# A change to a kernel

A Trainium2 kernel in raw Bass. Each change is traced through the code before it is run; then its result is given, and at the end why.

## The inputs

From the reference program:

~~~python
kernel_name = 'mk_sandwich_d1_jaxref_r8_b0f2b5'
~~~

The reference program's inputs, by name, type and shape:

~~~text
L0_attn_x: float32 [8, 256, 256]
L0_attn_Wq: float32 [256, 256]
L0_attn_Wk: float32 [256, 64]
L0_attn_Wv: float32 [256, 64]
L0_attn_Wo: float32 [256, 256]
L0_attn_b_out: float32 [256]
L0_ffn_w_router: float32 [8, 256]
L0_ffn_wg: float32 [8, 640, 256]
L0_ffn_wu: float32 [8, 640, 256]
L0_ffn_wd: float32 [8, 256, 640]
L0_ffn_sg: float32 [2, 640, 256]
L0_ffn_su: float32 [2, 640, 256]
L0_ffn_sd: float32 [2, 256, 640]
~~~

## The kernel

This version passes the check below. Parts that the changes do not touch are left out, as marked.

~~~python
from contextlib import ExitStack
import concourse.bass as bass
from concourse import mybir
F32 = mybir.dt.float32
F32R = mybir.dt.float32r
BF16 = mybir.dt.bfloat16
U32 = mybir.dt.uint32
ALU = mybir.AluOpType
ACT = mybir.ActivationFunctionType
AXX = mybir.AxisListType.X
P = 128
NB = 8
NT = 16
# ... lines 14 to 27 left out
LAST = len(CHUNKS)
# ... lines 29 to 34 left out
START = -18
LAG = 16
EARLY = 55
JOIN = 64
# ... lines 39 to 60 stand in the diff
    return [c[0] for c in CHUNKS].index(q)
def narrow(c):
    return DENSE <= c < LAST and UNITS[sequence(c) - 1][1] == 1
def wide_of(c):
# ... lines 65 to 69 left out
def splits():
    at, first = [0], {}
# ... lines 72 to 76 left out
    for q in range(1, NK + 2):
        for m in range(IC):
            use = first.get((q, m), LAST + m)
            w = max([n for n in range(min(use, LAST)) if at[n] <= at[min(use, LAST)] - AHEAD] + [DENSE - 2])
# ... lines 81 to 83 left out
            out.setdefault(c, []).append((q, m))
    return out
def plan():
    out = []
# ... lines 88 to 94 stand in the diff
                for what, at in stages.items():
# ... lines 96 to 101 stand in the diff
        for o in ORDER.split():
            if o == "2" and 0 <= n < 64:
                out.append(("pass2", n))
            if o == "x" and 0 <= n < 64:
                out.append(("exp", n))
            if o == "a":
                out.extend(("early", k) for k in firsts)
            if o == "d":
                out.extend(("tops", k) for k in firsts)
            if o == "b":
                out.extend(("late", k) for k in firsts)
            if o == "l":
                out.extend(("lates", k) for k in firsts)
            if o == "w" and 0 <= n - 2 < 64:
                out.append(("weigh", n - 2))
            if o == "W" and 0 <= n - 2 < 64 and n % 2:
# ... lines 118 to 129 stand in the diff
                        out.append(("neg", k // 4, 0))
                        halves.append([k // 4, 1])
            if o in ("m1", "m2", "m3"):
                for h in halves[:1]:
                    if h[1] == int(o[1]):
                        out.append(("neg", h[0], h[1]))
# ... lines 136 to 154 left out
    for c in range(NC + 4):
# ... lines 156 to 191 left out
        if c < NC + 1:
# ... lines 193 to 195 left out
            out.extend(("o_stats", i) for i in done)
        elif c == NC + 1:
            for t in range(4):
                out.append(("last", LAST4 + t))
            out.extend(("finish", LAST4 + t) for t in range(4))
    return out
def banks(stages):
    use, after, lates, pair, count, ring, crossed = {}, {}, {}, {}, [0] * 8, [3, 4, 5, 6], 0
# ... lines 204 to 210 stand in the diff
            for m in range(n):
                ring.remove(b + m)
                ring.append(b + m)
            if n == 2:
# ... lines 215 to 229 left out
        elif s[0] in ("rank", "token", "xt", "cross"):
# ... lines 231 to 239 left out
class Waits:
    def __init__(self, eng):
        self.eng, self.known = eng, {}
    def wait_ge(self, sem, value):
        if value > self.known.get(sem, 0):
            self.eng.wait_ge(sem, value)
            self.known[sem] = value
def build(nc, x, xt, wqkv, wo, bout, wr, wsh, wa, wb, wc, rope, cf32, cbf, crf, out):
    ctx = ExitStack()
    with ctx:
        def sem(name):
            return ctx.enter_context(nc.semaphore(name))
        def sb(name, shape, dt, stack=ctx):
            return stack.enter_context(nc.sbuf_tensor(name, shape, dt))
        PS = ctx.enter_context(nc.psum_tensor("PS", [P, 4096], F32))
        def bank(b, lo=0, hi=512):
            return PS[:, 512 * b + lo:512 * b + hi]
# ... lines 257 to 268 left out
        CF = sb("CF", [P, 512], F32)
        identf = CF[:, 0:128]
# ... lines 271 to 277 left out
        CR = sb("CR", [P, 256], BF16)
        ES = sb("ES", [P, NT, NE], F32)
        CMB = sb("CMB", [P, NT, NE], F32)
# ... lines 281 to 288 stand in the diff
        BB = sb("BB", [1, 3, 256], BF16, behind)
        BR = sb("BR", [1, 2, 256], F32, behind)
        B3 = sb("B3", [P, 256], BF16, behind)
        ones3 = sb("ones3", [P, 128], BF16, behind)
        EW = sb("EW", [P, NT, 2 * NE], F32, behind)
        behind.close()
# ... lines 295 to 297 left out
        def ab(name, shape, dt):
            return sb(name, shape, dt, att)
        QC = ab("QC", [P, 2, 32, 64], BF16)
        KC = ab("KC", [P, 2, NG, 2, 64], BF16)
        WQ = ab("WQ", [P, 2, 384], F32)
        ROPE = ab("ROPE", [P, 2, 16], F32)
        mean = ab("mean", [P, P], F32)
        RQ = ab("RQ", [P, 2, 384], F32)
        RA = ab("RA", [P, 2, 320], F32)
        RB = ab("RB", [P, 2, 320], F32)
        RR = ab("RR", [P, 2, 320], F32)
# ... lines 309 to 317 stand in the diff
        NBF = ab("NBF", [P, 2, 48], BF16)
        PF = ab("PF", [P, 3, 1536], F32)
        CB = ab("CB", [P, 166], BF16)
# ... lines 321 to 330 left out
        early = ExitStack()
# ... lines 332 to 336 left out
        late = ExitStack()
# ... lines 338 to 342 left out
        SG = sb("SG", [P, 3, 128], F32)
# ... lines 344 to 364 left out
        WIDX = sb("WIDX", [P, NK], U32)
        XG = sb("XG", [P, 2, 2, 256], F32)
        XGH = sb("XGH", [P, 2, 512], F32R)
# ... lines 368 to 379 stand in the diff
        d_sh = [sem(f"d_sh{k}") for k in range(3)]
        d_xn, d_xg, d_ys = ([sem(f"{n}{k}") for k in range(2)] for n in ("d_xn", "d_xg", "d_ys"))
        d_yg = [sem(f"d_yg{i}") for i in range(NT)]
        picked = [sem(f"picked{k}") for k in range(2)]
        dn4, l_acc = sem("dn4"), sem("l_acc")
# ... lines 385 to 391 stand in the diff
        o_st, o_mv, o_ve, o_rs, o_n, o_y = (sem(n) for n in ("o_st", "o_mv", "o_ve", "o_rs", "o_n", "o_y"))
        r_a, r_r = sem("r_a"), sem("r_r")
        q_1, q_2, q_3, q_4 = (sem(f"q_{k}") for k in range(1, 5))
        k_1, k_2, k_3, k_4, k_5 = (sem(f"k_{k}") for k in range(1, 6))
        v_1 = sem("v_1")
        n_0, n_1, n_2, n_3 = (sem(f"n_{k}") for k in range(4))
        right0, top0, laid, n_m, scored, expd, pv, sums, zeroed, ev = (sem(n) for n in ("right0", "top0", "laid", "n_m", "scored", "expd", "pv", "sums", "zeroed", "ev"))
        wrs, w_hi, w_lo, h_hi, h_lo, dn, rt, x_hi, ymix = (
            sem(n) for n in ("wrs", "w_hi", "w_lo", "h_hi", "h_lo", "dn", "rt", "x_hi", "ymix"))
        silu, rs_, w_idx, lay = sem("silu"), sem("slots"), sem("w_idx"), sem("lay")
        stages = plan()
        use, after, lates = banks(stages)
# ... lines 404 to 410 stand in the diff
                    KC[:, T, :, :, :].rearrange("p h u (s d) -> p h u s d", d=8))
        def dense(c):
            return not DENSE <= c < LAST
        def both(c, src):
            n = wide_of(c)
            if narrow(c):
                o = src[:, 0:2 * n].rearrange("p (i m f) -> p i m f", m=2, f=128)
# ... lines 418 to 423 left out
        def mixed(e, c):
            if 0 <= c:
                b, k = use["up", c, 1] if dense(c) else use["up", c]
                e.wait_ge(free[b], k)
# ... lines 428 to 435 left out
        def read(e, key):
            if key in use:
                b, k = use[key]
                e.wait_ge(free[b], k)
        def made(e, key):
            if key in use:
                b, k = use[key]
                e.wait_ge(full[b], k)
        block = ctx.enter_context(nc.Block())
        @block.tensor
        def _(eng):
            e = Waits(eng)
            def mm(o, l, r, start, stop=True):
                return eng.matmul(o, l, r, start=start, stop=stop, skip_group_check=True)
            def take(key):
                b, k = use[key]
                e.wait_ge(free[b], k - 1)
                e.wait_ge(n_m, after.get(key, 0))
                return b
            def half_turn(key, src, idn):
                c = take(key)
                for k in range(2):
                    t = eng.transpose(bank(c, 128 * k, 128 * k + 128), src[:, 128 * k:128 * k + 128], idn)
                t.then_inc(full[c], 1)
# ... lines 460 to 464 left out
            def tops(k, c, a):
                for j in range(2):
                    at = 256 * j + 128 * a
                    t = mm(bank(c, at, at + 128), heads(k, a, 0, 128)[:, j, :], side(k, a, 0, 128), False)
                return t
            def turned(n):
# ... lines 471 to 477 left out
            def early(k):
# ... lines 479 to 485 left out
            def pass2(n):
                for a in range(2):
                    e.wait_ge(d_nm[a], 16 * (n // 4 + 1))
# ... lines 489 to 493 left out
                mm(v[:, 0, :, :], side(n, 0, 128, 256), heads(n, 0, 128, 256), True).then_inc(right0, 1)
# ... lines 495 to 497 left out
                mm(o[0], side(n, 0, 0, 128), heads(n, 0, 0, 256), True).then_inc(scored, 1)
                e.wait_ge(right0, n + 1)
                mm(v[:, 1, :, :], side(n, 1, 128, 256), heads(n, 1, 128, 256), False).then_inc(scored, 1)
# ... lines 501 to 503 left out
            def late(k):
                c, f0, f1, m = lates[k]
                cs = (c, c + 1)
                e.wait_ge(free[c], f0)
                e.wait_ge(free[c + 1], f1)
# ... lines 509 to 516 left out
            def weigh(n):
# ... lines 518 to 521 left out
                if m == 0:
                    e.wait_ge(ev, h)
                for kb in range(2):
                    for r in range(4):
                        j, a = r // 2, r % 2
# ... lines 527 to 533 stand in the diff
                q, ic, n = CHUNKS[c]
                hi, lo = WH[q % 2], WL[q % 2]
                if c < 2:
                    e.wait_ge(expd, 64)
                e.wait_ge(w_lo, IC * q + ic + n)
                if dense(c):
# ... lines 540 to 542 left out
                    for m in range(2):
                        o = bank(take(("up", c, m)))
                        k6 = 0
                        for k in range(2):
                            at = 768 * ic + 256 * k + 128 * m
# ... lines 548 to 552 left out
                        t.then_inc(full[use["up", c, m][0]], 1)
# ... lines 554 to 567 left out
                else:
                    for m in range(2):
                        o = bank(b, 256 * m, 256 * m + 256)
                        k6 = 0
                        for k in range(2):
                            at = 768 * ic + 256 * k + 128 * m
# ... lines 574 to 585 left out
            def down(c):
# ... lines 587 to 591 left out
                for k in range(parts):
                    b = 4 + k // 2 if dense(c) else 4 + q % 2
                    lies = 0 if narrow(c) else k % 2
                    at = 768 * (ic + k) + 512 if narrow(c) else 768 * ic + 512
# ... lines 596 to 623 left out
            def turn_block(k):
# ... lines 625 to 627 left out
                for q in range(n):
                    for h in range(2):
                        at = 128 * n * h + 128 * q
                        t = eng.transpose(bank(c, at, at + 128), XG[:, k % 2, q, 128 * h:128 * h + 128], identf)
                t.then_inc(full[c], 1)
            for s in stages:
                what, i = s[0], s[1]
                if what == "mean":
                    e.wait_ge(zero, 1)
                    e.wait_ge(d_wq, 16)
                    c = take(s)
                    for k in range(2):
                        t = mm(bank(c, 0, 384), mean[:, :], WQ[:, k, :], k == 0, k == 1)
                    t.then_inc(full[c], 1)
# ... lines 642 to 648 stand in the diff
                    t.then_inc(full[c], 1)
                elif what == "early":
                    early(i)
                elif what == "late":
                    late(i)
                elif what == "turn":
# ... lines 655 to 657 left out
                    for T in range(2):
                        t = eng.transpose(o[0:48, 128 * T:128 * T + 128], NBF[:, T, :], ident)
                    t.then_inc(full[c], 1)
                elif what == "pass2":
# ... lines 662 to 684 stand in the diff
                    half_turn(s, YY[:, i % 2, :], identf)
                elif what == "b_route":
                    read(e, ("b_turn2", i))
                    e.wait_ge(wrs, 2)
                    c = take(s)
                    for k in range(2):
                        for a in (XH, XL):
                            t = mm(bank(c, 0, 16), a[:, k, 128 * i:128 * i + 128], WRX[:, k, :, :].rearrange("p a e -> p (a e)"),
# ... lines 693 to 700 left out
                elif what == "ring" and s[1][0] == 6:
                    e.wait_ge(ev, 32)
# ... lines 703 to 709 left out
        def _(eng):
            e = Waits(eng)
            eng.dma_start(WQ[:, :, :], wqkv.rearrange("(k p) n -> p k n", p=P)).then_inc(d_wq, 16)
            eng.dma_start(CF[:, :], cf32).then_inc(d_cf, 16)
            def copy(o, i):
                return eng.activation(o, i, ACT.Copy)
# ... lines 716 to 722 stand in the diff
                    made(e, ("f_qkv", i))
                    e.wait_ge(f_rs, i + 1)
                    e.wait_ge(r_a, i - 1)
                    e.wait_ge(v_1, i - 1)
                    eng.activation(RQ[:, i % 2, :], bank(c, 0, 384), ACT.Copy, scale=RS[:, i:i + 1]).then_inc(free[c], 1)
                elif what == "k_first":
                    T, r, vb, v, R, Rt, Q, K = parts_of(i)
                    e.wait_ge(r_r, i + 1)
                    e.wait_ge(zero, 5)
                    e.wait_ge(d_k[T], 16 * (i // 2))
                    copy(K[:, :, 0, 1:6:2, :], R[:, 32:40, :].unsqueeze(2).broadcast_to([P, 8, 3, 8])).then_inc(k_1, 1)
                elif what == "k_third":
                    T, r, vb, v, R, Rt, Q, K = parts_of(i)
                    e.wait_ge(k_2, i + 1)
                    copy(K[:, :, 0, 2:5:2, :], Rt[:, 32:40, :].unsqueeze(2).broadcast_to([P, 8, 2, 8])).then_inc(k_3, 1)
                elif what == "k_twice":
                    T = i % 2
                    e.wait_ge(k_5, i + 1)
                    copy(KC[:, T, :, 1, 0:48], KC[:, T, :, 0, 0:48]).then_inc(k_4, 1)
                elif what == "turned":
                    made(e, ("turn", i))
                    for a in range(2):
                        e.wait_ge(d_nm[a], 16 * (i - 1))
                    copy(NMT[:, i % 2, :], bank(c, 0, 128).bitcast(BF16)[0:48, :]).then_inc(free[c], 1)
                elif what == "exp":
                    e.wait_ge(scored, 2 * i + 2)
                    e.wait_ge(pv, i - 2)
                    eng.activation(PF[:, i % 3, :], PS[:, 0:1536], ACT.Exp, scale=SCALE).then_inc(expd, 1)
# ... lines 751 to 762 stand in the diff
                    e.wait_ge(d_xn[i % 2], 16 * (i // 2))
                    copy(YY[:, i % 2, :], bank(c, 0, 256)).then_inc(b_y, 1)
                    eng.activation(bank(c, 0, 256), bank(c, 0, 256), ACT.Square, accum_out=BN[:, 16 + i, 0:1]).then_inc(free[c], 1)
                elif what == "b_norm2":
                    e.wait_ge(c_nb, i + 1)
                    eng.activation(YY[:, i % 2, :], X1[:, i, :], ACT.Identity, bias=BN[:, 16 + i, 1:2], scale=RS[:, 32 + i:33 + i]).then_inc(c_x2, 1)
                elif what == "b_high":
# ... lines 770 to 772 left out
                elif what == "b_kept":
                    made(e, ("b_route", i))
                    copy(EW[:, i, :], bank(c, 0, 16)).then_inc(free[c], 1)
                elif what == "split":
# ... lines 777 to 788 left out
                    copy(WH[q % 2][:, 768 * m:768 * m + 768], RAW[raw_of(q)][:, 768 * m:768 * m + 768]).then_inc(w_hi, 1)
                elif what == "up":
# ... lines 791 to 795 left out
                    eng.activation(ss, both(i, bank(b))[0], ACT.Silu).then_inc(free[b] if dense(i) else silu, 1)
                elif what == "hh":
                    n = wide_of(i)
                    e.wait_ge(dn, i - 3)
                    if narrow(i):
                        made(e, ("cross", i))
                        copy(HH[:, i % 4, 0:n], bank(use["cross", i][0], 0, n)).then_inc(h_hi, 1)
                    else:
                        mixed(e, i)
                        copy(HH[:, i % 4, 0:n], HF[:, i % 2, 0:n]).then_inc(h_hi, 1)
                elif what == "xt":
# ... lines 807 to 810 left out
                    copy(XGH[:, i % 2, 0:n], bank(c, 0, n)).then_inc(x_hi, 1)
                elif what == "down" and not dense(i) and ends(i):
# ... lines 813 to 818 left out
                    copy(YO[:, q % 2, 0:n, :].rearrange("p q d -> p (q d)"), bank(b, 0, 256 * n)).then_inc(free[b], 1)
# ... lines 820 to 825 left out
        def _(eng):
# ... lines 827 to 829 left out
            def rope_part(i):
                T, r, vb, v, R, Rt, Q, K = parts_of(i)
# ... lines 832 to 839 left out
                eng.tensor_tensor(rb[:, :, 1, :], qk[:, :, 0, :], S[:, :, 1, :], ALU.mult).then_inc(r_a, 1)
            def first(i):
                T, r, vb, v, R, Rt, Q, K = parts_of(i)
# ... lines 843 to 845 left out
                e.wait_ge(zero, 5)
                e.wait_ge(d_q[T], 16 * (i // 2))
                eng.tensor_copy(Q[:, :, 0:3, :], R[:, 0:32, :].unsqueeze(2).broadcast_to([P, 32, 3, 8])).then_inc(q_1, 1)
            def second(i):
                T, r, vb, v, R, Rt, Q, K = parts_of(i)
# ... lines 851 to 853 left out
                eng.tensor_tensor(Rt[:, 32:40, :], R[:, 32:40, :], K[:, :, 0, 1, :], ALU.subtract).then_inc(k_2, 1)
            def third(i):
                T, r, vb, v, R, Rt, Q, K = parts_of(i)
                e.wait_ge(q_2, i + 1)
                eng.tensor_copy(Q[:, :, 3:5, :], Rt[:, 0:32, :].unsqueeze(2).broadcast_to([P, 32, 2, 8])).then_inc(q_3, 1)
                e.wait_ge(q_3, i + 1)
                eng.tensor_tensor(Q[:, :, 5, :], Rt[:, 0:32, :], Q[:, :, 3, :], ALU.subtract).then_inc(q_4, 1)
            def fourth(i):
                T, r, vb, v, R, Rt, Q, K = parts_of(i)
                e.wait_ge(k_3, i + 1)
                eng.tensor_tensor(K[:, :, 0, 0, :], Rt[:, 32:40, :], K[:, :, 0, 2, :], ALU.subtract).then_inc(k_5, 1)
            def maxima(k, part):
# ... lines 866 to 868 left out
                if part == 0:
                    c = use["early", k][0]
                    made(e, ("early", k))
                    eng.tensor_reduce(o, bank(c).rearrange("p (h t) -> p h t", t=128), AXX, ALU.max, negate=True).then_inc(free[c], 1)
                else:
                    c = lates[k][0]
# ... lines 875 to 891 stand in the diff
                    src = BO if k == 2 else WO[:, k, :]
                    eng.bn_stats(BN[:, 48 + k, :], src[:, :]).then_inc(wo_s, 1)
                    e.wait_ge(wo_s, 2 * k + 1)
                    eng.bn_aggr(MV[:, 48 + k, :], BN[:, 48 + k, :]).then_inc(wo_s, 1)
                    e.wait_ge(wo_s, 2 * k + 2)
                    eng.tensor_scalar(src[:, :], src[:, :], MV[:, 48 + k, 0:1], None, ALU.subtract, ALU.bypass).then_inc(wo_c, 1)
# ... lines 898 to 913 left out
            def pick(part, k):
# ... lines 915 to 917 left out
                sg, s1, s2 = SG[:, 0, w], SG[:, 1, w], SG[:, 2, w]
# ... lines 919 to 947 left out
            def places():
# ... lines 949 to 951 left out
                eng.scalar_tensor_tensor(out=CUM[:, :, :], in0=BASE[:, :, :], scalar=1.0 / 256, in1=NBK[:, :, :], op0=ALU.mult, op1=ALU.add).then_inc(lay, 1)
                eng.tensor_scalar(BACK1[:, 0, :], NBK[:, 0, :], 256.0, None, ALU.mult, ALU.bypass)
                eng.tensor_scalar(BACK1[:, 1, :], BASE[:, 1, :], 0.5, None, ALU.mult, ALU.bypass).then_inc(lay, 1)
                eng.tensor_tensor(SL[:, :, :], rank, BASE[:, 0, :].unsqueeze(1).broadcast_to([P, NT, NE]), ALU.add)
                e.wait_ge(lay, 3)
                eng.tensor_scalar(FST[:, 0:1], CUM[:, 0, 7:8], 2.0, float(SUB - NE), ALU.mult, ALU.max).then_inc(lay, 1)
                eng.tensor_tensor(EQ[:, :, :], rank, BACK1[:, 0, :].unsqueeze(1).broadcast_to([P, NT, NE]), ALU.is_ge).then_inc(free[c], 1)
                eng.scalar_tensor_tensor(out=BACK1[:, 2, :], in0=CUM[:, 0, :], scalar=-256.0, in1=BACK1[:, 1, :], op0=ALU.mult, op1=ALU.add).then_inc(lay, 1)
                e.wait_ge(lay, 4)
                eng.tensor_scalar(FST[:, 1:2], FST[:, 0:1], 128.0, None, ALU.mult, ALU.bypass).then_inc(lay, 1)
# ... lines 962 to 971 left out
            def choose(k):
# ... lines 973 to 1030 left out
                elif k == 13:
                    eng.tensor_tensor(GE[:, :, :, :], units.rearrange("p (w k) -> p w k", w=2).unsqueeze(3).broadcast_to([P, 2, NK, NE]),
                                      CUM[:, :, :].unsqueeze(2).broadcast_to([P, 2, NK, NE]), ALU.is_ge)
                    eng.tensor_tensor(EQ[:, :, :], EQ[:, :, :], CMB[:, :, :], ALU.mult).then_inc(rt, 1)
# ... lines 1035 to 1037 left out
                    eng.scalar_tensor_tensor(out=EB[:, 0, :], in0=EB[:, 0, :], scalar=NE - 0.5, in1=EB[:, 0, :], op0=ALU.is_lt, op1=ALU.mult).then_inc(rs_, 1)
# ... lines 1039 to 1041 left out
                    eng.tensor_scalar(EB[:, 0, :], EB[:, 0, :], float(NE - 1), float(P), ALU.min, ALU.mult).then_inc(rs_, 1)
# ... lines 1043 to 1046 left out
                elif k == 20:
                    c = use["token", 0][0]
                    made(e, ("token", 0))
                    eng.tensor_copy(IDS[:, :], bank(c, 0, 2 * SUB)).then_inc(free[c], 1)
                    e.wait_ge(free[c], use["token", 0][1])
# ... lines 1052 to 1059 left out
            def up(c):
# ... lines 1061 to 1072 left out
                eng.tensor_tensor(hf, ss, both(c, bank(b))[1], ALU.mult).then_inc(free[b], 1)
            def combine(c):
                tg = (c if c < DENSE else c - LAST) // IC
                e.wait_ge(dn, c + 1)
                for q in range(4):
# ... lines 1078 to 1085 left out
                    if q % 2:
                        t.then_inc(free[b], 1)
            def mix(i):
                tg, q = i // 4, i % 4
                b, k = use["down", IC * tg, 4 + q // 2]
                e.wait_ge(free[b], k)
                e.wait_ge(rt, 23)
                e.wait_ge(d_yg[i], 32)
                for k in range(2):
                    e.wait_ge(ymix, 2 * i + k)
                    eng.scalar_tensor_tensor(out=ACC[:, i, :], in0=YG[:, i % (NT - 1), k, :], scalar=WAB[:, k, i:i + 1], in1=ACC[:, i, :],
                                             op0=ALU.mult, op1=ALU.add).then_inc(ymix, 1)
            for s in stages:
                what, i = s[0], s[1]
                if what == "mean":
                    c = use[s][0]
                    made(e, s)
# ... lines 1103 to 1109 stand in the diff
                    eng.bn_aggr(MV[:, i, :], BN[:, i, :]).then_inc(f_mv, 1)
                elif what == "f_rope":
                    rope_part(i)
                elif what == "f_first":
                    first(i)
                elif what == "f_second":
                    second(i)
                elif what == "f_third":
                    third(i)
                elif what == "f_fourth":
                    fourth(i)
                elif what == "tops":
# ... lines 1122 to 1129 stand in the diff
                    eng.scalar_tensor_tensor(out=X1[:, i, :], in0=YY[:, i % 2, :], scalar=RS[:, 16 + i:17 + i], in1=X1[:, i, :],
                                             op0=ALU.mult, op1=ALU.add).then_inc(b_x1, 1)
                elif what == "b_stats2":
                    e.wait_ge(b_x1, i + 1)
                    eng.bn_stats(BN[:, 32 + i, :], X1[:, i, :]).then_inc(c_st, 1)
                elif what == "b_dev2":
                    e.wait_ge(c_st, i + 1)
                    eng.bn_aggr(MV[:, 32 + i, :], BN[:, 32 + i, :]).then_inc(c_mv, 1)
                elif what == "b_low":
                    c, k = use["b_turn2", i]
                    e.wait_ge(c_xh, i + 1)
                    eng.tensor_tensor(XL[:, :, 128 * i:128 * i + 128], bank(c, 0, 256).rearrange("p (k t) -> p k t", k=2),
                                      XH[:, :, 128 * i:128 * i + 128].bitcast(F32), ALU.subtract).then_inc(free[c], 1)
# ... lines 1143 to 1155 left out
                elif what == "hl":
                    n = wide_of(i)
                    e.wait_ge(h_hi, i + 1)
                    if narrow(i):
                        c = use["cross", i][0]
                        eng.tensor_tensor(HL[:, i % 4, 0:n], bank(c, 0, n), HH[:, i % 4, 0:n].bitcast(F32), ALU.subtract).then_inc(free[c], 1)
                    else:
                        eng.tensor_tensor(HL[:, i % 4, 0:n], HF[:, i % 2, 0:n], HH[:, i % 4, 0:n].bitcast(F32), ALU.subtract).then_inc(h_lo, 1)
                elif what == "xt":
# ... lines 1165 to 1167 left out
                    eng.tensor_tensor(XGL[:, i % 2, 0:n], bank(c, 0, n), XGH[:, i % 2, 0:n].bitcast(F32), ALU.subtract).then_inc(free[c], 1)
# ... lines 1169 to 1173 left out
                elif what == "o_stats":
                    q = i % 4
                    b, k = use["down", LAST + IC * (i // 4), 4 + q // 2]
                    e.wait_ge(free[b], k)
# ... lines 1178 to 1200 left out
        def _(eng):
            e = Waits(eng)
            eng.memset(mean[:, :], 1.0 / 256).then_inc(zero, 1)
            eng.memset(mhalf[:, :], -0.5)
            eng.memset(QC[:, :, :, 48:64], 0.0).then_inc(zero, 1)
            eng.memset(KC[:, :, :, :, 48:64], 0.0).then_inc(zero, 1)
            e.wait_ge(zero, 3)
            eng.memset(KC[:, :, :, :, 48:51], 1.0)
            e.wait_ge(d_cb, 16)
            for T in range(2):
                own = slice(51 + 3 * T, 54 + 3 * T)
                eng.tensor_copy(QC[:, T, :, own], CB[:, 160:163].unsqueeze(1).broadcast_to([P, 32, 3]))
                t = eng.tensor_copy(KC[:, T, :, :, own], CB[:, 163:166].unsqueeze(1).unsqueeze(2).broadcast_to([P, NG, 2, 3]))
# ... lines 1214 to 1220 stand in the diff
            e.wait_ge(zero, 8)
            eng.memset(ones3[0:3, :], 1.0).then_inc(zero, 1)
            e.wait_ge(zero, 9)
            def deviation(i, ve, rs, k):
# ... lines 1225 to 1227 left out
            def neg(m, part):
                src = NM[:, m % 2, :, :].rearrange("p t (i a) -> p t a i", a=2)
                nb = NBF[:, :, :].rearrange("p t (a s i) -> p t a s i", a=2, s=3)
                nr = NR[:, :, :].rearrange("p t (a i) -> p t a i", a=2)
                if part == 0:
# ... lines 1233 to 1236 left out
                    eng.tensor_copy(nb[:, :, :, 0, :], src).then_inc(n_0, 1)
                elif part == 1:
                    e.wait_ge(n_0, m + 1)
                    eng.tensor_tensor(nr, src, nb[:, :, :, 0, :], ALU.subtract).then_inc(n_1, 1)
# ... lines 1241 to 1280 left out
            for s in stages:
# ... lines 1282 to 1289 left out
                elif what == "f_rope":
                    T, r, vb, v, R, Rt, Q, K = parts_of(i)
# ... lines 1292 to 1294 left out
                elif what == "b_dev":
                    read(e, ("b_out", i))
                    eng.tensor_scalar(VE[:, 16 + i:17 + i], BN[:, 16 + i, 0:1], 1.0 / 256, EPS, ALU.mult, ALU.add).then_inc(b_ve, 1)
                    e.wait_ge(b_ve, i + 1)
                    eng.tensor_tensor(RS[:, 16 + i:17 + i], VE[:, 16 + i:17 + i], mhalf[:, :], ALU.pow).then_inc(b_rs, 1)
                elif what == "b_dev2":
# ... lines 1301 to 1303 left out
                    eng.tensor_scalar(BN[:, 16 + i, 1:2], MV[:, 32 + i, 0:1], RS[:, 32 + i:33 + i], -1.0, ALU.mult, ALU.mult).then_inc(c_nb, 1)
# ... lines 1305 to 1326 left out
                    eng.tensor_tensor(X1[:, i, :], X1[:, i, :], ACC[:, i, :], ALU.add).then_inc(o_y, 1)
        @block.sync
        def _(eng):
# ... lines 1330 to 1339 stand in the diff
            eng.dma_start(CB[:, :].bitcast(mybir.dt.uint16), cbf).then_inc(d_cb, 16)
            load_xt(1)
            load_x(1)
            def constants():
                eng.dma_start(WO[:, :, :], wo.rearrange("(k p) n -> p k n", p=P)).then_inc(d_wo, 16)
# ... lines 1345 to 1352 left out
            for s in stages:
# ... lines 1354 to 1360 left out
                elif what == "k":
# ... lines 1362 to 1366 left out
                    if T and b < NB - 2:
                        load_xt(b + 2)
                        load_x(b + 2)
                    if i == 1:
# ... lines 1371 to 1376 stand in the diff
                    for a in range(2):
                        eng.dma_start(QT[64 * a + 48:64 * a + 51, b % 3, 8 * h:8 * h + 8, :],
                                      NMT[24 * a:24 * a + 24, i % 2, :]).then_inc(d_nm[a], 16)
                elif what == "prepare" and i == 4:
                    e.wait_ge(wo_c, 7)
                    e.wait_ge(zero, 8)
# ... lines 1383 to 1387 left out
                elif what == "down" and not dense(i) and ends(i):
# ... lines 1389 to 1391 left out
                    e.wait_ge(free[b], k)
# ... lines 1393 to 1424 left out
def kernel(L0_attn_x, L0_attn_Wq, L0_attn_Wk, L0_attn_Wv, L0_attn_Wo, L0_attn_b_out, L0_ffn_w_router,
# ... lines 1426 to 1455 left out
    for name, a in data.items():
        a = np.ascontiguousarray(a)
        arrays["in_" + name] = a
        args.append(nc.dram_tensor("in_" + name, a.shape, mybir.dt.from_np(a.dtype), kind="ExternalInput").ap())
    args.append(nc.dram_tensor("out_0", (2048, 256), F32, kind="ExternalOutput").ap())
# ... lines 1461 to 1463 left out
~~~

## The check

Each version is built for the chip and then run in the instruction-level simulator with its race detector on. The run must end, and the outputs must be finite and agree with the reference within bounds. A version can fail by a data race, a semaphore race, a deadlock, NaN or inf, wrong values, a read of memory that it has not written, or a refusal by the build. The simulator fills memory that was never written with NaN and refuses most reads of bytes that still belong to an earlier tile.

## Change 1, to the kernel above

~~~diff
--- before.py
+++ after.py
@@ -39,22 +39,23 @@
 LAST4 = NT - 4
 SCALE = 8 ** -0.5
 NEVER = -1e30
-FRONT = {"f_stats": -94, "f_dev": -93, "f_qkv": -78, "f_taken": -79, "f_rope": -74, "f_first": -69, "f_second": -67, "f_third":
-         -63, "k_first": -67, "k_third": -64, "f_fourth": -61, "k_twice": -59, "q": -59, "k": -57}
-FRONT0 = {"f_stats": -102, "f_dev": -93, "f_qkv": -79, "f_taken": -79, "f_rope": -80, "f_first": -73, "f_second": -72,
-          "f_third": -67, "k_first": -71, "k_third": -68, "f_fourth": -65, "k_twice": -63, "q": -67, "k": -67}
-FRONT1 = {"f_stats": -98, "f_dev": -96, "f_qkv": -78, "f_taken": -79, "f_rope": -79, "f_first": -79, "f_second": -73, "f_third":
-          -69, "k_first": -73, "k_third": -70, "f_fourth": -67, "k_twice": -65, "q": -61, "k": -60}
-BACK = {"b_turn": 47, "b_turned": 45, "b_out": 53, "b_taken": 53, "b_dev": 55, "b_add": 57, "b_stats2": 61, "b_dev2": 63,
-        "b_norm2": 65, "b_turn2": 70, "b_high": 70, "b_low": 68, "b_route": 75, "b_kept": 75}
-ORDER = "a 2 x b d l s0 s1 m0 s2 w v W V t m1 m2 m3 s3 T"
+FRONT = {"f_stats": -101, "f_dev": -97, "f_qkv": -77, "f_taken": -77,
+         "f_rope": -75, "f_first": -69, "f_second": -67, "f_third": -65, "k_first": -69, "k_third": -66, "f_fourth": -63, "k_twice": -61, "q": -58, "k": -57}
+FRONT0 = {"f_stats": -101, "f_dev": -97, "f_qkv": -77, "f_taken": -77,
+         "f_rope": -75, "f_first": -69, "f_second": -67, "f_third": -65, "k_first": -69, "k_third": -66, "f_fourth": -63, "k_twice": -61, "q": -58, "k": -57}
+FRONT1 = {"f_stats": -101, "f_dev": -97, "f_qkv": -77, "f_taken": -77,
+         "f_rope": -75, "f_first": -69, "f_second": -67, "f_third": -65, "k_first": -69, "k_third": -66, "f_fourth": -63, "k_twice": -61, "q": -58, "k": -57}
+BACK = {"b_out": 60, "b_taken": 60, "b_dev": 62, "b_add": 67, "b_stats2": 67,
+        "b_dev2": 67, "b_norm2": 72, "b_turn2": 77, "b_high": 77, "b_low": 79, "b_route": 82, "b_kept": 82}
+TURN = {"fetch": 27, "invert": 32, "store": 33, "spread": 36, "divide": 40}
+ORDER = "a 2 x s0 d s1 b l s2 v m0 t T w W m1 m2 m3 s3"
 PICKS = ((0, 14), (14, 2))
-TAILS = (3, 2, 1, 2, 2, 3, 1, 1, 3, 3, 1, 2, 1, 3)
-RANK, TOKEN, ROWS0 = 11, 18, 19.0
-PICK = {3: [(0, 0)], 4: [(0, 1)], 5: [(0, 2), (0, 3), (0, 4)], 6: [(0, 5), (0, 6)], 7: [(0, 7), (0, 8)], 8: [(0, 9), (1, 0), (1,
-        1)], 9: [(1, 2), (1, 3), (1, 4), (1, 5), (1, 6), (1, 7), (1, 8), (1, 9)]}
-CHOOSE = {9: [0], 10: [1, 2, 3, 4, 5, 6, 7], 11: [8], 12: [9, 10, 11, 12], 13: [13, 14], 14: [15], 15: [16, 17, 18], 16: [19],
-          17: [20], 18: [21, 22]}
+TAILS = (2,) * 14
+RANK, TOKEN, ROWS0 = 10, 17, 19.5
+PICK = {4: [(0, k) for k in range(5)], 5: [(0, 5), (0, 6)], 6: [(0, 7), (0, 8)], 7: [(0, 9)],
+        8: [(1, k) for k in range(10)]}
+CHOOSE = {9: (0, 1, 2), 11: (3, 4, 5, 6, 7, 8, 9), 12: (10, 11, 12), 13: (13, 14, 15), 14: (16, 17), 15: (18, 19),
+          17: (20,), 18: (21, 22)}
 def sequence(c):
     return CHUNKS[c][0]
 def first_of(q):
@@ -88,7 +89,7 @@
     ahead = {}
     for n in range(64):
         ahead.setdefault(n - min(LEAD, LEAD + n // 2), []).append(n)
-    halves, turns, turned, pairs, divided = [], [], [], [], []
+    halves, turns, turned, pairs = [], [], [], []
     def sides(n):
         for b in range(NB):
             for stages, lag in (((FRONT0, FRONT1)[b] if b < 2 else FRONT, LAG), (BACK, 16)):
@@ -96,6 +97,9 @@
                     for T in range(2):
                         if n == max(32 * b + at + lag * T, 4 * START):
                             out.append((what, 2 * b + T))
+        for what, at in TURN.items():
+            if (n - at) % 16 == 0 and 0 <= (n - at) // 16 < NT:
+                out.append((what, (n - at) // 16))
     out.append(("mean", 0))
     def step(n):
         firsts = ahead.get(n, [])
@@ -118,12 +122,8 @@
                 out.append(("weighed", (n - 2) // 2))
                 pairs.append((n - 2) // 2)
             if o == "v":
-                out.extend(("back", k) for k in pairs)
-                divided.extend(pairs)
+                out.extend(("moved", k) for k in pairs)
                 pairs.clear()
-            if o == "V":
-                out.extend(("divide", k) for k in divided)
-                divided.clear()
             if o == "m0":
                 for k in firsts:
                     if k % 4 == 3:
@@ -204,7 +204,7 @@
     for s in stages:
         if s[0] == "ring":
             ring = list(s[1])
-        elif s[0] in ("mean", "f_qkv", "early", "late", "turn", "back", "b_turn", "b_out", "b_turn2", "b_route"):
+        elif s[0] in ("mean", "f_qkv", "early", "late", "turn", "b_out", "b_turn2", "b_route"):
             n = 2 if s[0] == "late" else 1
             b = min((b for b in ring if b + n - 1 in ring), key=lambda b: max(ring.index(b + m) for m in range(n)))
             wide = max(pair.get(b + m, 0) for m in range(n))
@@ -281,8 +281,8 @@
         WRF = sb("WRF", [P, 16], F32)
         WRX = sb("WRX", [P, 2, 2, 8], F32R)
         behind = ExitStack()
-        CTX = sb("CTX", [P, 2, 2, 256], F32, behind)
-        CTT = sb("CTT", [P, 2, 256], F32, behind)
+        CV = sb("CV", [P, 2, 2, 256], F32, behind)
+        CS = sb("CS", [P, 2, 256], F32, behind)
         YY = sb("YY", [P, 2, 256], F32, behind)
         BO = sb("BO", [P, 256], F32, behind)
         WO = sb("WO", [P, 2, 256], F32, behind)
@@ -309,9 +309,9 @@
         RT = ab("RT", [P, 2, 320], F32)
         QT = ab("QT", [P, 3, 16, 256], BF16)
         KT = ab("KT", [P, 3, NG, 256], BF16)
-        VZ = ab("VZ", [P, 4, 2, 4, 96], F32)
+        VZ = ab("VZ", [P, 4, 2, 4, 64], F32)
         YC = ab("YC", [P, 2, 256], F32)
-        RC = ab("RC", [P, 2, 8], F32)
+        RC = ab("RC", [P, 2, 32], F32)
         NMT = ab("NMT", [48, 2, 256], BF16)
         NM = ab("NM", [P, 2, 2, 16], F32)
         NR = ab("NR", [P, 2, 16], F32)
@@ -368,12 +368,15 @@
         XGL = sb("XGL", [P, 2, 512], F32R)
         YO = sb("YO", [P, 2, 2, 256], F32)
         XN2 = nc.dram_tensor("xn2", (NT * P, 256), F32, kind="Internal").ap()
+        YD = nc.dram_tensor("yd", (2, 2, P, 256), F32, kind="Internal").ap()
+        RD = nc.dram_tensor("rd", (2, P, 32), F32, kind="Internal").ap()
         YS = nc.dram_tensor("ys", (SUB * P, 256), F32, kind="Internal").ap()
         full = [sem(f"full{b}") for b in range(8)]
         free = [sem(f"free{b}") for b in range(8)]
-        d_x = [sem(f"d_x{b}") for b in range(NB)]
+        d_x = [sem(f"d_x{b}") for b in range(4)]
         d_q, d_k = ([sem(f"d_{n}{T}") for T in range(2)] for n in "qk")
-        d_nm = [sem(f"d_nm{a}") for a in range(2)]
+        d_nm, d_yd, d_cv, d_rc, d_rd, d_cs = ([sem(f"{n}{a}") for a in range(2)] for n in ("d_nm", "d_yd", "d_cv", "d_rc", "d_rd", "d_cs"))
+        divided = sem("divided")
         d_cf, d_wq, d_rp, d_cb, d_wo, d_bo, d_wr, d_cr, d_out = (
             sem(n) for n in ("d_cf", "d_wq", "d_rp", "d_cb", "d_wo", "d_bo", "d_wr", "d_cr", "d_out"))
         d_raw = [[sem(f"d_raw{r}{k}") for k in range(3)] for r in range(2)]
@@ -385,7 +388,7 @@
         zero = sem("zero")
         wo_s, wo_c, d_b3 = sem("wo_s"), sem("wo_c"), sem("d_b3")
         f_st, f_mv, f_ve, f_rs = (sem(n) for n in ("f_st", "f_mv", "f_ve", "f_rs"))
-        d_xt = [sem(f"d_xt{b}") for b in range(NB)]
+        d_xt = [sem(f"d_xt{b}") for b in range(4)]
         centred = sem("centred")
         b_y, b_ve, b_rs, b_x1 = (sem(n) for n in ("b_y", "b_ve", "b_rs", "b_x1"))
         c_st, c_mv, c_ve, c_rs, c_x2, c_xh, c_nb = (sem(n) for n in ("c_st", "c_mv", "c_ve", "c_rs", "c_x2", "c_xh", "c_nb"))
@@ -404,7 +407,7 @@
         def parts_of(i):
             T = i % 2
             r = RQ[:, T, :]
-            return (T, r, VZ[:, (i // 2) % 4, T, :, :].rearrange("p a (m x) -> p a m x", x=48), r[:, 320:384].rearrange("p (a m d) -> p a m d", m=2, d=8),
+            return (T, r, VZ[:, (i // 2) % 4, T, :, :].rearrange("p a (m x) -> p a m x", x=32), r[:, 320:384].rearrange("p (a m d) -> p a m d", m=2, d=8),
                     RR[:, i % 2, :].rearrange("p (h d) -> p h d", d=8),
                     RT[:, i % 2, :].rearrange("p (h d) -> p h d", d=8),
                     QC[:, T, :, :].rearrange("p h (s d) -> p h s d", d=8),
@@ -527,7 +530,7 @@
                         at = 1024 + 256 * a + 128 * j if kb else 512 * a + 256 * j
                         n_q = 128 if kb else 256
                         o = PS[32 * r:32 * r + 32, 512 * 7 + 128 * kb:512 * 7 + 256]
-                        t = mm(o, VZ[:, b % 4, kb, g // 2, 32 * m:32 * m + 32], PF[:, n % 3, at:at + n_q],
+                        t = mm(o, VZ[:, b % 4, kb, g // 2, 16 * m:16 * m + 32], PF[:, n % 3, at:at + n_q],
                                m + kb == 0, m == 1 and kb == 1)
                 t.then_inc(pv, 1)
             def up(c):
@@ -642,7 +645,7 @@
                 elif what == "f_qkv":
                     e.wait_ge(centred, 1)
                     read(e, ("mean", 0))
-                    e.wait_ge(d_xt[i // 2], 16)
+                    e.wait_ge(d_xt[i // 2 % 4], 16 * (i // 8 + 1))
                     c = take(s)
                     for k in range(2):
                         t = mm(bank(c, 0, 384), XT[:, k, 128 * i:128 * i + 128], WQ[:, k, :], k == 0, k == 1)
@@ -662,23 +665,15 @@
                     pass2(i)
                 elif what == "weigh":
                     weigh(i)
-                elif what == "back":
-                    e.wait_ge(ev, i + 1)
-                    e.wait_ge(d_cf, 16)
-                    half_turn(s, YC[:, i % 2, :], identf)
-                elif what == "b_turn":
-                    for k in range(4):
-                        read(e, ("back", 4 * (i // 2) + k))
-                    half_turn(s, CTX[:, i // 2 % 2, i % 2, :], identf)
                 elif what == "b_out":
-                    read(e, ("b_turn", i))
+                    e.wait_ge(divided, 2 * (i // 2) + 2)
                     e.wait_ge(wo_c, 2)
                     e.wait_ge(d_b3, 48)
                     e.wait_ge(zero, 9)
                     c = take(s)
                     mm(bank(c, 0, 256), ones3[:, :], B3[:, :], True, False)
                     for k in range(2):
-                        t = mm(bank(c, 0, 256), CTT[:, i % 2, 128 * k:128 * k + 128], WO[:, k, :], False, k == 1)
+                        t = mm(bank(c, 0, 256), CV[:, i // 2 % 2, k, 128 * (i % 2):128 * (i % 2) + 128], WO[:, k, :], False, k == 1)
                     t.then_inc(full[c], 1)
                 elif what == "b_turn2":
                     e.wait_ge(c_x2, i + 1)
@@ -716,7 +711,7 @@
             for s in stages:
                 what, i = s[0], s[1]
                 made_by = {"f_taken": "f_qkv", "turned": "turn",
-                           "b_turned": "b_turn", "b_taken": "b_out", "b_high": "b_turn2", "b_kept": "b_route", "xt": "xt"}.get(what)
+                           "b_taken": "b_out", "b_high": "b_turn2", "b_kept": "b_route", "xt": "xt"}.get(what)
                 if made_by:
                     c, k = use[made_by, i]
                 if what == "f_taken":
@@ -751,12 +746,8 @@
                 elif what == "weighed":
                     h = i
                     e.wait_ge(pv, 2 * h + 2)
-                    made(e, ("back", h - 2))
+                    e.wait_ge(d_yd[h % 2], 16 * (h // 2))
                     copy(YC[:, h % 2, :], bank(7, 0, 256)).then_inc(ev, 1)
-                elif what == "b_turned":
-                    made(e, ("b_turn", i))
-                    made(e, ("b_out", i - 2))
-                    copy(CTT[:, i % 2, :], bank(c, 0, 256)).then_inc(free[c], 1)
                 elif what == "b_taken":
                     made(e, ("b_out", i))
                     made(e, ("b_turn2", i - 2))
@@ -875,17 +866,6 @@
                     e.wait_ge(laid, 2 * k + 2)
                     eng.tensor_reduce(o.rearrange("p (j a) -> p a j", a=2), bank(c, 0, 1024).rearrange("p (a j t) -> p a j t", a=2, j=2),
                                       AXX, ALU.max, negate=True).then_inc(n_m, 1)
-            def divide(k):
-                b, a = k // 4, k % 4
-                c = use["back", k][0]
-                src = bank(c, 0, 256).rearrange("p (t h x) -> p t h x", t=2, x=16)
-                made(e, ("back", k))
-                read(e, ("back", k - 1))
-                eng.reciprocal(RC[:, :, :], src[:, :, :, 8]).then_inc(sums, 1)
-                made(e, ("b_turn", 2 * b - 3))
-                e.wait_ge(sums, k + 1)
-                eng.tensor_tensor(CTX[:, b % 2, :, 64 * a:64 * a + 64].rearrange("p t (h d) -> p t h d", d=8), src[:, :, :, 0:8],
-                                  RC[:, :, :].unsqueeze(3).broadcast_to([P, 2, 8, 8]), ALU.mult).then_inc(free[c], 1)
             def prepare(k):
                 if k < 3:
                     e.wait_ge(d_bo if k == 2 else d_wo, 16)
@@ -1103,7 +1083,7 @@
                     for k in range(2):
                         eng.tensor_tensor(WQ[:, k, :], WQ[:, k, :], bank(c, 0, 384), ALU.subtract).then_inc((centred, free[c])[k], 1)
                 elif what == "f_stats":
-                    e.wait_ge(d_x[i // 2], 16)
+                    e.wait_ge(d_x[i // 2 % 4], 16 * (i // 8 + 1))
                     eng.bn_stats(BN[:, i, :], X1[:, i, :]).then_inc(f_st, 1)
                 elif what == "f_dev":
                     e.wait_ge(f_st, i + 1)
@@ -1122,8 +1102,14 @@
                     maxima(i, 0)
                 elif what == "lates":
                     maxima(i, 1)
+                elif what == "invert":
+                    e.wait_ge(d_rc[i % 2], 16 * (i // 2 + 1))
+                    eng.reciprocal(RC[:, i % 2, :], RC[:, i % 2, :]).then_inc(sums, 1)
                 elif what == "divide":
-                    divide(i)
+                    e.wait_ge(d_cs[i % 2], 16 * (i // 2 + 1))
+                    e.wait_ge(d_cv[i % 2], 16 * (i // 2 + 1))
+                    v = CV[:, i // 2 % 2, i % 2, :]
+                    eng.tensor_tensor(v, v, CS[:, i % 2, :], ALU.mult).then_inc(divided, 1)
                 elif what == "b_add":
                     e.wait_ge(b_rs, i + 1)
                     e.wait_ge(b_y, i + 1)
@@ -1214,7 +1200,7 @@
             t.then_inc(zero, 1)
             eng.memset(VZ[:, :, :, :, :], 0.0).then_inc(zero, 1)
             e.wait_ge(zero, 5)
-            eng.memset(VZ[:, :, :, :, :].rearrange("p b k a (m x) -> p (b k a m) x", x=48)[:, :, 8:9], 1.0).then_inc(zero, 1)
+            eng.memset(VZ[:, :, :, :, :].rearrange("p b k a (m x) -> p (b k a m) x", x=32)[:, :, 8:9], 1.0).then_inc(zero, 1)
             e.wait_ge(zero, 6)
             eng.memset(ones3[:, :], 0.0).then_inc(zero, 1)
             eng.memset(B3[:, :], 0.0).then_inc(zero, 1)
@@ -1330,10 +1316,10 @@
             e = Waits(eng)
             def load_x(b):
                 eng.dma_start(X1[:, 2 * b:2 * b + 2, :],
-                              x[256 * b:256 * b + 256, :].rearrange("(t p) d -> p t d", p=P)).then_inc(d_x[b], 16)
+                              x[256 * b:256 * b + 256, :].rearrange("(t p) d -> p t d", p=P)).then_inc(d_x[b % 4], 16)
             def load_xt(b):
                 eng.dma_start(XT[:, :, 256 * b:256 * b + 256],
-                              xt[:, 256 * b:256 * b + 256].rearrange("(k p) t -> p k t", p=P)).then_inc(d_xt[b], 16)
+                              xt[:, 256 * b:256 * b + 256].rearrange("(k p) t -> p k t", p=P)).then_inc(d_xt[b % 4], 16)
             load_xt(0)
             load_x(0)
             eng.dma_start(ROPE[:, :, :], rope).then_inc(d_rp, 16)
@@ -1371,6 +1357,28 @@
                         constants()
                     elif i == 5:
                         shared(0, 0)
+                elif what == "moved":
+                    K, h = i // 2, i % 2
+                    e.wait_ge(ev, i + 1)
+                    for d in (d_cv, d_rc):
+                        e.wait_ge(d[K % 2], 16 * (K // 2))
+                    eng.dma_start(YD[K % 2, h], YC[:, h, :]).then_inc(d_yd[h], 16)
+                elif what == "fetch":
+                    rows = YD[i % 2].rearrange("h (g x) t -> (h g) x t", x=16)
+                    for d in d_yd:
+                        e.wait_ge(d, 16 * (i + 1))
+                    e.wait_ge(d_rd[i % 2], 16 * (i // 2))
+                    eng.dma_start(RC[:, i % 2, :], rows[:, 8, :].rearrange("h (c t) -> h c t", c=8)).then_inc(d_rc[i % 2], 16)
+                    made(e, ("b_out", 2 * (i // 2) - 3))
+                    eng.dma_start(CV[:, i // 2 % 2, i % 2, :], rows[:, 0:8, :]).then_inc(d_cv[i % 2], 16)
+                elif what == "store":
+                    e.wait_ge(sums, i + 1)
+                    e.wait_ge(d_cs[i % 2], 16 * (i // 2))
+                    eng.dma_start(RD[i % 2], RC[:, i % 2, :]).then_inc(d_rd[i % 2], 16)
+                elif what == "spread":
+                    e.wait_ge(d_rd[i % 2], 16 * (i // 2 + 1))
+                    e.wait_ge(divided, i - 1)
+                    eng.dma_start(CS[:, i % 2, :], RD[i % 2].rearrange("(h c) t -> h (c t)", c=8).unsqueeze(1).broadcast_to([16, 8, 256])).then_inc(d_cs[i % 2], 16)
                 elif what == "turned":
                     b, h = i // 2, i % 2
                     read(e, ("turn", i))
~~~

### Trace

1. Hunks in order.
- Stage tables: `FRONT*`, `BACK`, new `TURN`, `ORDER`, `TAILS`, `RANK`, `TOKEN`, `ROWS0`, `PICK`, `CHOOSE`.
- `plan`: `moved` replaces `back`; `TURN` stages are emitted in `sides`.
- `banks`: `back` and `b_turn` take no bank.
- SBUF: `CTX`/`CTT` become `CV`/`CS` at equal size; `VZ` goes from 96 to 64 columns; `RC` goes from `[P,2,8]` to `[P,2,32]`.
- DRAM: `YD`, `RD`. Semaphores: `d_x`, `d_xt` fall to 4 each; `d_yd, d_cv, d_rc, d_rd, d_cs` (two each) and `divided` are new.
- PE: `weigh` slices `16*m`; `f_qkv` waits modulo 4; `b_out` reads `CV`.
- ACT: `weighed` waits `d_yd`; `b_turned` goes.
- DVE: `f_stats` waits modulo 4; `invert` and a new `divide`.
- GpSimd: the ones memset uses x=32.
- SP: loads modulo 4; `moved`, `fetch`, `store`, `spread`.

2. Does the narrower `VZ` keep the two heads apart? For m=0, columns 0:32 hold V in 0..7, the one at 8 and zeros after. For m=1, columns 16:48 put column 32 on output row 16 and column 40 on row 24. Formerly 32:64 put column 48 on row 16. The memset at x=32 covers columns 8 and 40. The output is identical, and every row of 0..31 is written.

3. Do the DRAM views restore feature order? Pair 4b+2k+h goes to `YD[K%2,h]`, K=2b+k. The view `"h (g x) t -> (h g) x t"` has h step 128 rows and g step 16 rows with count 8, so they merge: 16 heads. `rows[:, 0:8, :]` is [16,8,256], landing on partition 64h+8g+x, 256 values each. The old `divide` wrote feature 64a+8h+d with a=2k+h, the same place. `b_out` takes `CV[:, buf, k, 128T:...]` as [feature, token], which is what the transposed `CTT` was.

4. Sums: row 8 of each head, [16,8,32], lands on `RC` partition 8·head+chunk. `RD` read as `"(h c) t -> h (c t)"` gives [16,256], broadcast over 8, so `CS` partition 8·head+x carries all 256 reciprocals. Counts agree: 4096, then 32768. Unequal ranks in a DMA also stand in the `QT`/`NMT` copy, [3,8,256] against [24,256]. Partitions on the SBUF side come from dim 0, as the DMA page of the Trainium skill requires. Sources repeat; destinations do not.

5. `YC` reuse. Pair h waits `d_yd[h%2] >= 16*(h//2)`: h=0 none, h=2 16, h=17 128, h=31 240. These are the stores two pairs back. `moved` waits `ev >= i+1` and `d_cv`, `d_rc >= 16*(K//2)`. K=2 needs 16, so fetch 0 has landed before `YD[0]` is overwritten. K=15 needs 112, from the seven odd fetches 1..13.

6. Can two DMAs be in flight on one `d_yd[h]`? Store K+1 follows `ev` for pair 2K+2+h, which waited 16(K+1). No. `fetch` i+2 needs `moved`, which waited for fetch i. `store` i+2 waits `d_cs` of i, which waited `d_rd`. `spread` i+2 waits `d_rd` of i+2, so spread i had finished. One in flight on each, which meets the skill's warning about shared DMA semaphores.

7. `RC`, `CV`, `CS` overwrite. `fetch` waits `d_rd >= 16*(i//2)`: store i-2 has read `RC`. For `CV`, i=4 (b=2) waits `made b_out 1`; i=15 waits b_out 11, the last reader of that half. For i<4 the key is negative and skipped, with nothing to protect. `spread` waits `divided >= i-1`, so divide i-2 has read `CS`. DVE `divide` waits both loads; `b_out` waits `divided` 2b+2, up to 16, the exact total. In-place `v` has equal input and output positions.

8. Loads modulo 4: tile 0 waits 16, tile 8 waits 32, tile 15 waits 32. Load b+4 is issued at `k` of tile 2(b+2)+1, after that block has passed the front chain in order on DVE and PE, which had already passed the waits for b. Block b+2 loads at side 32b-41; `f_stats` is at 32b-37 and `f_qkv` at 32b-13. Closed.

9. Does the plan order cycle? Four sides make a step. Pair 2i+1 is appended by `W` at step 4i+5 and emitted by `v` at step 4i+6; `fetch` is at side 16i+27, s3 of step 4i+6, after it. Then invert 32, store 33, spread 36, divide 40. `b_out` stands at 32b+60, after divide 2b+1 at 32b+56. `b_out(2b-3)` is at 32b+12, before fetch 2b at 32b+27. The last `moved` falls at step 66, as `back` did.

10. Could `late` take the bank held by `b_turn2`, released by `b_low` two sides later on DVE behind `lates`? That would be a cycle. `b_turn2` (77, s1) moves its bank to the ring's end. Of pairs (3,4), (4,5), (5,6), one always omits that bank, and its largest index is below 3, so it is chosen. A `turn` afterwards takes the fourth bank, older than `b_turn2`'s. No cycle. Front order: f_first/k_first -69, f_second -67, k_third -66, f_third -65, f_fourth -63, k_twice -61, q -58, k -57, each after its visible producer. `k` for T=1 stays at step 8b-11 for all b, the old offset for b>=2.

11. Tail: the loop range is left out. If tails start at `JOIN`=64, tile 13's `b_kept` formerly fell at side 283, step 70, chunk 3, matching `PICK` 3; now it falls at 290, step 72, chunk 4, matching `PICK` 4. Tile 15 falls at 322, step 80, chunk 8, matching (1,k). `TAILS` still sums to 28. `rank` moves to chunk 10 while choose 3..9 are in 11; what feeds it is not printed. `TOKEN` 17 meets choose 20 at 17.

12. Space and semaphores: `VZ` loses 4096 bytes and `RC` gains 192, so `att` shrinks. Semaphores: -8 and +11, net +3; the total is not printed. The members of `att` after `VZ` move under the buffers that overlay them, whose waits are left out. No printed unchanged line waits on `back`, `b_turn` or `sums`.

13. No printed line fails. The riskiest new access is `fetch` overwriting `CV` while `b_out` may read it; `made(e, ("b_out", 2 * (i // 2) - 3))` closes it. What remains is unseen: overlay waits, the inputs of `rank`, and the semaphore total. The forecast is a pass.

Verdict before the run: it passes the check (chance of passing: 70 in 100).

### Result

The version failed with a data race.

~~~text
RaceCondition: Single-core race (core 0)
READ(CF) without proper synchronization with prior op WRITE(CF) that updates d_cf to 16, but this READ only waited on d_cf >= 0. The prior op is SDMA packets on HWDGE queue of Activation (qActDynamicHW) engines 0,1,2,3,4,5,6,7,8,9,10,11,12,13,14,15 (#1 on engine 0).
Prior Instruction I-6404 : ACT DMACopy out=[dt.float32@CF_set:[[512, 128], [1, 512]]] in=[dt.float32@in_cf32_set:[[512, 128], [1, 512]]] queue=qActDynamicHW mode=Copy oob_is_err=True cce_op=AluOpType.bypass single_packet=False ant_dge_precooked=True  update:S[d_cf]+=16
Current Instruction I-1045 :  PE Matmult wait:S[n_m]>=26 out=[dt.float32@PS_set+1536:[[4096, 128], [1, 128]]] in=[dt.float32@CF_set:[[512, 128], [1, 128]], dt.float32@YY_set:[[512, 128], [1, 128]]] start_tensor_calc=True stop_tensor_calc=True is_transpose=True tile_size=(128, 128) tile_position=(0, 0) 
~~~

## Trying a fix

The current instruction is a PE transpose into `PS` from column 1536, bank 3, with operands `CF` and `YY`: `half_turn(s, YY[:, i % 2, :], identf)` in `b_turn2`. `identf` is `CF[:, 0:128]`, loaded from the Activation queue, which raises `d_cf` to 16. The wait `n_m>=26` shown is its own; toward `d_cf` it has 0. The `c_x2` wait orders `YY`, not that load. Formerly PE ran `e.wait_ge(d_cf, 16)` in `back`, ahead of every `b_turn2`, and queue order carried it onward. Change 1 deleted `back`, and that wait with it. PE must therefore wait again before its first use of `identf`. Restoring it at `b_turn2` suffices: `Waits` remembers it, and `turn_block`, which also reads `identf`, likely follows in PE order. No other deleted line waited on a constant's load.

~~~diff
--- before.py
+++ after.py
@@ -678,4 +678,5 @@
                 elif what == "b_turn2":
                     e.wait_ge(c_x2, i + 1)
+                    e.wait_ge(d_cf, 16)
                     half_turn(s, YY[:, i % 2, :], identf)
                 elif what == "b_route":
~~~

The load of `CF` is the only printed increment of `d_cf`, so 16 means all of it has landed, and no PE work feeds that load, so the wait cannot close a cycle. No space or semaphore is added. The risk is a fault the first one hid: the DMA chain now uses `YC` and `RC` until the last tile's `store`, and waits guarding later buffers over that space are left out. A pass is somewhat likelier than not. Chance of passing: 64 in 100.

The patched version passed the check.

The run confirms that the restored wait closes the reported race and that the change's other lines pass with it; the patched version was not run on a chip. The patch cures the fault with one PE wait on a load issued at the start and gives up no part of the change. That `turn_block` runs after `b_turn2` on PE remains a guess at left-out lines. Of the two buffers that the try names, only `RC` is in use until the last `store`; the last read of `YC` is that of the last `moved`. The printed code shows no further place to mend.

## Why change 1 failed

A read must be ordered after a DMA load that another engine issued, by a wait on the load's semaphore in front of it or by order that an earlier wait carries to it; the message shows that here there was neither. For a DMA only the full count of 16 says that the data has landed, by the Trainium skill's DMA page. Before the change, `b_turn2` had no such wait of its own: one executed earlier in PE's in-order stream protected it. The restored line is a real ordering edge, not a silencer.

On a chip nothing printed orders the load before the read. The load is issued at the start and the transpose comes far later, so wrong data there is possible by the rule but unlikely in time; not run.

The trace in hindsight. Step 1 recorded `back` as replaced in `plan` and taking no bank, but left out its deleted PE body, and no step listed the waits that went with it. Step 12 checked the removal only by asking who still waits on `back`, `b_turn` or `sums`, which is the reverse question. The deleted wait stands in the diff, and the `half_turn` of `b_turn2` follows a few lines on without one; the load and the definition of `identf` are printed too.

Step 13's "No printed line fails" is therefore false, and so is its claim that what remains is unseen. It named `fetch` over `CV` as the riskiest access, although `CF` had just lost its ordering. Step 12's wording "No printed unchanged line waits on `back`" holds, but decides nothing here. Its sum of 11 new semaphores is right: ten in the pairs plus `divided`.

Step 10's stage order is not at fault: the patched version keeps it and passes.

To carry over. When a stage is deleted from an in-order engine stream, list each semaphore wait in its body and find every later instruction, on that engine or on one that waits for it, that reads or overwrites what the wait covered, constants such as an identity matrix included. Each needs some other order, or the wait must be put back.
